# Second expert pass: residual rows loaded one body at a time, and scaling joined with the residual add per expert pair

A Trainium2 kernel in raw Bass, reviewed for correctness before it was run.

## The reference

~~~python
import numpy as np
import jax
import jax.numpy as jnp
def _softmax(x, axis=-1):
    return jax.nn.softmax(x, axis=axis)
def _gelu(x):
    return jax.nn.gelu(x, approximate=True)
def _silu(x):
    return jax.nn.silu(x)
def _sigmoid(x):
    return jax.nn.sigmoid(x)
def _layernorm(x, axis=-1, eps=1e-05):
    m = jnp.mean(x, axis=axis, keepdims=True)
    v = jnp.var(x, axis=axis, keepdims=True)
    return (x - m) / jnp.sqrt(v + eps)
def _scatter_add(tgt, idx, src, axis=0):
    return tgt.at[idx].add(src)
def _segment_sum(src, seg, n):
    return jax.ops.segment_sum(src, seg, n)
kernel_name = 'mk_macaron_d1_jaxref_r8_a82a2f'
def setup_inputs(seed: int=0):
    np.random.seed(seed)
    _w = jnp.asarray
    def _L0_attn_setup():
        import jax, jax.numpy as jnp
        import numpy as np
        DECAY = 0.95
        def smear(x, decay):
            a = jnp.full_like(x, decay)
            def combine(c1, c2):
                a1, b1 = c1
                a2, b2 = c2
                return (a1 * a2, a2 * b1 + b2)
            _, y = jax.lax.associative_scan(combine, (a, x), axis=1)
            return y
        key = jax.random.key(seed)
        ks = jax.random.split(key, 5)
        B, S, E, M = (4, 512, 256, 256)
        x = jax.random.normal(ks[0], (B, S, E), dtype=jnp.float32)
        s = 0.02
        Wv = jax.random.normal(ks[1], (E, M), dtype=jnp.float32) * s
        Wg = jax.random.normal(ks[2], (E, M), dtype=jnp.float32) * s
        bg = jnp.zeros((M,), dtype=jnp.float32)
        Wq = jax.random.normal(ks[3], (E, M), dtype=jnp.float32) * s
        bq = jnp.zeros((M,), dtype=jnp.float32)
        Wo = jax.random.normal(ks[4], (M, E), dtype=jnp.float32) * s
        return {'x': x, 'Wv': Wv, 'Wg': Wg, 'bg': bg, 'Wq': Wq, 'bq': bq, 'Wo': Wo}
    _L0_attn_in = _L0_attn_setup()
    def _L0_ffn_setup():
        import jax, jax.numpy as jnp
        import numpy as np
        B, S, D_IN, D_OUT, E = (4, 128, 256, 256, 32)
        MASK_DENSITY = 0.3
        THRESH = 0.5
        key = jax.random.key(seed)
        k_x, k_w, k_m, k_r = jax.random.split(key, 4)
        x = jax.random.normal(k_x, (B, S, D_IN), dtype=jnp.float32)
        bound = np.sqrt(1.0 / D_IN) * np.sqrt(3.0)
        weight = jax.random.uniform(k_w, (D_OUT, D_IN), minval=-bound, maxval=bound, dtype=jnp.float32)
        scale = jnp.ones((D_OUT,), dtype=jnp.float32)
        expert_masks = (jax.random.uniform(k_m, (E, D_OUT, D_IN)) < MASK_DENSITY).astype(jnp.float32)
        router_w = 0.01 * jax.random.normal(k_r, (E, D_IN), dtype=jnp.float32)
        return {'x': x, 'weight': weight, 'scale': scale, 'expert_masks': expert_masks, 'router_w': router_w}
    _L0_ffn_in = _L0_ffn_setup()
    _d = {'L0_attn_x': _L0_attn_in['x'], 'L0_attn_Wv': _L0_attn_in['Wv'], 'L0_attn_Wg': _L0_attn_in['Wg'], 'L0_attn_bg': _L0_attn_in['bg'], 'L0_attn_Wq': _L0_attn_in['Wq'], 'L0_attn_bq': _L0_attn_in['bq'], 'L0_attn_Wo': _L0_attn_in['Wo'], 'L0_ffn_weight': _L0_ffn_in['weight'], 'L0_ffn_scale': _L0_ffn_in['scale'], 'L0_ffn_expert_masks': _L0_ffn_in['expert_masks'], 'L0_ffn_router_w': _L0_ffn_in['router_w']}
    _x0 = _d['L0_attn_x']
    _d['L0_attn_x'] = jax.random.normal(jax.random.fold_in(jax.random.key(seed), 1), (8, 256, 256), dtype=_x0.dtype)
    del _x0
    return _d
def reference(L0_attn_x, L0_attn_Wv, L0_attn_Wg, L0_attn_bg, L0_attn_Wq, L0_attn_bq, L0_attn_Wo, L0_ffn_weight, L0_ffn_scale, L0_ffn_expert_masks, L0_ffn_router_w):
    def _L0_attn_ref(x, Wv, Wg, bg, Wq, bq, Wo):
        import jax, jax.numpy as jnp
        import numpy as np
        DECAY = 0.95
        def smear(x, decay):
            a = jnp.full_like(x, decay)
            def combine(c1, c2):
                a1, b1 = c1
                a2, b2 = c2
                return (a1 * a2, a2 * b1 + b2)
            _, y = jax.lax.associative_scan(combine, (a, x), axis=1)
            return y
        scale = jnp.float32(np.sqrt(1.0 - DECAY))
        gate = jax.nn.sigmoid(jnp.einsum('bse,em->bsm', x, Wg) + bg)
        store = jnp.einsum('bse,em->bsm', x, Wv) * gate * scale
        mem = smear(store, DECAY)
        que = jax.nn.sigmoid(jnp.einsum('bse,em->bsm', x, Wq) + bq)
        load = mem * que * scale
        return jnp.einsum('bsm,me->bse', load, Wo)
    def _L0_ffn_ref(x, weight, scale, expert_masks, router_w):
        import jax, jax.numpy as jnp
        import numpy as np
        B, S, D_IN, D_OUT, E = (4, 128, 256, 256, 32)
        MASK_DENSITY = 0.3
        THRESH = 0.5
        logits = jnp.einsum('bsd,ed->bse', x, router_w)
        probs = jax.nn.softmax(logits, axis=-1)
        top1_w = jnp.max(probs, axis=-1)
        top1_idx = jnp.argmax(probs, axis=-1)
        w_q = jnp.clip(jnp.round(weight / THRESH), -1.0, 1.0)
        w_scaled = w_q * scale[:, None]
        out0 = jnp.zeros((x.shape[0], x.shape[1], weight.shape[0]), dtype=x.dtype)
        def body(out, inputs):
            e_idx, mask_e = inputs
            y = jnp.einsum('bsi,oi->bso', x, w_scaled * mask_e)
            sel = (top1_idx == e_idx)[..., None]
            out = jnp.where(sel, y * top1_w[..., None], out)
            return (out, None)
        out, _ = jax.lax.scan(body, out0, (jnp.arange(E), expert_masks))
        return out
    x = L0_attn_x
    x = x + 0.5 * _L0_ffn_ref(_layernorm(x, axis=-1), L0_ffn_weight, L0_ffn_scale, L0_ffn_expert_masks, L0_ffn_router_w)
    x = x + _L0_attn_ref(_layernorm(x, axis=-1), L0_attn_Wv, L0_attn_Wg, L0_attn_bg, L0_attn_Wq, L0_attn_bq, L0_attn_Wo)
    x = x + 0.5 * _L0_ffn_ref(_layernorm(x, axis=-1), L0_ffn_weight, L0_ffn_scale, L0_ffn_expert_masks, L0_ffn_router_w)
    return x
_drawn_inputs = setup_inputs
def setup_inputs(seed=0):
    import zlib
    import numpy as np
    out = dict(_drawn_inputs(seed))
    spreads = {'L0_attn_bg': (0.0, 0.8), 'L0_attn_bq': (0.0, 0.8), 'L0_ffn_scale': (1.0, 0.2)}
    factors = {'L0_attn_Wv': 8.0, 'L0_attn_Wg': 8.0, 'L0_attn_Wq': 8.0, 'L0_attn_Wo': 8.0}
    for name, (base, spread) in spreads.items():
        noise = np.random.default_rng([zlib.crc32(name.encode()), seed]).standard_normal(out[name].shape)
        drawn = base * np.exp(spread * noise) if base else spread * noise
        out[name] = jnp.asarray(drawn.astype(out[name].dtype))
    for name, factor in factors.items():
        out[name] = (out[name] * factor).astype(out[name].dtype)
    return out
~~~

## The kernel before

This version passed the check below.

Parts that the change does not touch are left out, as marked.

~~~python
from contextlib import ExitStack
import numpy as np
import concourse.bass as bass
from concourse import mybir
F32 = mybir.dt.float32
F32R = mybir.dt.float32r
BF16 = mybir.dt.bfloat16
I32 = mybir.dt.int32
U32 = mybir.dt.uint32
U16 = mybir.dt.uint16
ALU = mybir.AluOpType
ACT = mybir.ActivationFunctionType
AX = mybir.AxisListType
P = 128
EPS = 1e-5
DECAY = 0.95
THRESH = 0.5
TILES_PER_GROUP = 4
CHUNK = 4
BODY = 2 * CHUNK
AHEAD = 16
def macaron_block(nc, x, wv, wg, bg, wq, bq, wo, weight, scale, masks, router, out):
    B, S, D = x.shape
    E = masks.shape[0]
    TOKENS = B * S
    TILES = TOKENS // P
    J = TILES_PER_GROUP
    GROUPS = TILES // J
    GT = J * P
    SEQS = GT // S
    KC = D // P
    ROUNDS = TOKENS // P
    SKIP = 1 << 16
    CHUNKS = E // CHUNK
    PAIRS = E // 2
    BP = BODY // 2
    GATE = float(np.float32(np.sqrt(1.0 - DECAY))) ** 2 / 4
# ... lines 38 to 41 left out
    W = D + 2
    ROW = (W, W + D)
    xs_dram = [nc.dram_tensor(f"rows_by_expert{L}", (E * P, ROW[L]), F32, kind="Internal").ap() for L in range(2)]
    ys_dram = nc.dram_tensor("results_by_token", (TOKENS, D), F32, kind="Internal").ap()
# ... lines 46 to 48 left out
    LAST_ROW = E * P - 1
    assert 2 * TILES == E
    with ExitStack() as ctx:
        def sb(name, shape, dt=F32):
            return ctx.enter_context(nc.sbuf_tensor(name, shape, dt))
        def psum(name):
            return ctx.enter_context(nc.psum_tensor(name, [P, 512], F32))
        def sem(name):
            return ctx.enter_context(nc.semaphore(name))
# ... lines 58 to 107 left out
        NI = 3 * GROUPS
# ... lines 109 to 131 left out
        XT = [psum("XT0"), psum("XT1")]
        PJ = [psum("PG"), psum("PV"), psum("PQ")]
        O = [psum("O0"), psum("O1")]
        RT = psum("RT")
        LG = [[O[g % 2][:, 0:J * E] for g in range(GROUPS)],
              [(RT if g < 2 else PJ[0])[:, 0:J * E] for g in range(GROUPS)]]
        RK = [[PJ[2][:, 0:J * E]] * GROUPS,
              [RT[:, J * E:2 * J * E] if g < 1 else PJ[2][:, 0:J * E] for g in range(GROUPS)]]
        CN = RT[:, 2 * J * E:2 * J * E + E]
        LOW = RT[:, 2 * J * E + E:2 * J * E + E + 1]
# ... lines 142 to 170 left out
        F, A = [("F", False)] * 2, [("A", True)] * 2
        uses = GROUPS * F + [("E", True)] * PAIRS + A
        XT_EXP = [GROUPS * 2, 0]
        XT_ATT, XT_FFN = [XT_EXP[0] + PAIRS], [[2 * g for g in range(GROUPS)], []]
# ... lines 175 to 185 left out
        LO_EXP = [lo_before(XT_EXP[L]) for L in range(2)]
        Y_CREDIT, W_CREDIT, M_CREDIT = 2, 2, 2
# ... lines 188 to 196 left out
        def _(sp):
            def load_masks(c, b, dst):
                sp.dma_start(dst, mask_rows[:, c * KC * CHUNK:(c + 1) * KC * CHUNK, :]).then_inc(mask_in[b], 16)
            def clear_rows(L, done):
                for c in range(E // BODY):
                    for at, width in ((0, W), (W, D))[0:L + 1]:
                        sp.dma_start(xs_tiles[L][:, c * BODY:(c + 1) * BODY, at:at + width],
                                     ones_f[:, 0:width].unsqueeze(1).to_broadcast([P, BODY, width])).then_inc(done, 16)
            for g in range(GROUPS):
                sp.dma_start(xt[:, tiles(g), :], x_rows[:, tiles(g), :]).then_inc(x_in[g], 16)
# ... lines 207 to 213 left out
            clear_rows(0, cleared)
            for c in range(AHEAD // CHUNK):
                load_masks(c, c, early_masks[c])
            sp.dma_start(scale_b[:, :], scale.partition_broadcast(P)).then_inc(scale_in, 16)
            for k, w in enumerate((wg, wv, wq, wo)):
                sp.dma_start(w_raw[:, k], w.rearrange("(c p) m -> p c m", p=P)).then_inc(att_in, 16)
            def next_masks(c):
                last = c - 1 if c >= AHEAD // CHUNK + 2 else c - AHEAD // CHUNK + 1
                sp.wait_ge(mask_T, CHUNK * last)
                sp.wait_ge(mask_tested, M_CREDIT + CHUNK * last)
                load_masks(c, c % 2, mask_raw[:, c % 2])
            def load_rows(L, c, b):
                sp.dma_start(xs[:, b * CHUNK:(b + 1) * CHUNK, :],
                             xs_tiles[L][:, bass.ds(c * CHUNK, CHUNK), 0:W]).then_inc(xs_in[b], 16)
            def next_rows(L, c, b):
                sp.wait_ge(xt_full, XT_EXP[L] + CHUNK // 2 * (c - 1))
                sp.sem_inc(sp_turns, 1)
                sp.wait_ge(ids_taken, taken(L, c - 1))
                load_rows(L, c, b)
            def rounds(L):
                with sp.If(rounds_needed(sp, L)):
                    v = rd[L]
                    with sp.Fori(0, ROUNDS) as r:
                        with sp.Fori(0, E) as e:
                            n = r * E + e
                            sp.wait_ge(v["scat"], 16 * TILES * (r + 1))
                            sp.sem_inc(sp_turns, 1)
                            sp.wait_ge(v["tile_free"], n + 1)
                            sp.dma_start(xs[:, 0:1, :], xs_tiles[L][:, bass.ds(e, 1), 0:W]).then_inc(v["rows"], 16)
                            if L == 1:
                                sp.dma_start(x_one.unsqueeze(1), xs_tiles[L][:, bass.ds(e, 1), W:W + D]
                                             ).then_inc(v["rows"], 16)
                            sp.dma_start(mask_raw[:, 0, 0:KC, :], mask_rows[:, bass.ds(e * KC, KC), :]
                                         ).then_inc(v["mask"], 16)
                    sp.wait_ge(v["tile_free"], ROUNDS * E + 1)
                    if L == 1:
                        clear_rows(L, v["cleared"])
                        sp.wait_ge(v["cleared"], 2 * 16 * (E // BODY))
            next_masks(AHEAD // CHUNK)
            sp.wait_ge(cleared, 16 * (E // BODY))
            sp.wait_ge(qT_full, 1)
            sp.wait_ge(scattered, 16 * TILES)
            load_rows(0, 0, 0)
            load_rows(0, 1, 1)
            next_masks(AHEAD // CHUNK + 1)
            for c in range(2):
                next_rows(0, c + 2, c)
                next_masks(AHEAD // CHUNK + 2 + c)
            with sp.Fori(1, CHUNKS // 2 - 1) as i:
                for b in range(2):
                    next_rows(0, 2 * i + b + 2, b)
            for b in range(2):
                sp.wait_ge(returned[b], 16 * E // 2)
            rounds(0)
            for g in range(GROUPS):
                sp.dma_start(xf[:, tiles(g), 0:D], ys_tiles[:, tiles(g), :]).then_inc(loaded[g], 16)
            clear_rows(1, cleared)
            rounds(1)
            sp.wait_ge(scattered, 2 * 16 * TILES)
            load_rows(1, 0, 0)
            load_rows(1, 1, 1)
            for i in range(1, E // BODY):
                if i > 1:
                    sp.wait_ge(x_exp_in, 16 * (i - 1))
                experts_ = slice((i if i > 1 else 0) * BODY, (i + 1) * BODY)
                sp.dma_start(x_exp[:, experts_, :], xs_tiles[1][:, experts_, W:W + D]).then_inc(x_exp_in, 16)
                for c in range(2 * i, 2 * i + 2):
                    next_rows(1, c, c % 2)
            for b in range(2):
                sp.wait_ge(returned[b], 16 * E)
        @block.gpsimd
        def _(pool):
            pool.memset(ones_f[:, :], 1.0).then_inc(ones_f_done, 1)
            pool.memset(neg_half[:, :], -0.5).then_inc(neg_half_done, 1)
            pool.wait_ge(ones_f_done, 1)
            pool.affine_select(out=ident[:, :], in_=ones_f[:, 0:P], pattern=[[1, P]], compare_op=ALU.is_equal,
                               fill=0.0, base=0, channel_multiplier=-1).then_inc(ident_done, 1)
            pool.iota(iota_e[:, :], pattern=[[1, E]], base=0, channel_multiplier=0).then_inc(iota_done, 1)
            pool.wait_ge(ones_done, 1)
            pool.affine_select(out=below[:, :], in_=ones[:, :], pattern=[[1, P]], compare_op=ALU.is_gt,
                               fill=0.0, base=0, channel_multiplier=-1).then_inc(below_done, 1)
            pool.wait_ge(neg_half_done, 1)
            def inv_std(kind, n, q):
                pool.wait_ge(ln[kind]["var"], n + 1)
                pool.tensor_tensor(rstd[:, q, :], var_eps[:, q, :], neg_half[:, :], ALU.pow).then_inc(ln[kind]["rstd"], 1)
            def scatter_tile(L, t, done):
                pool.indirect_dma_start(xs_dram[L], bass.IndirectOffsetOnAxis(ap=row[:, t:t + 1], axis=0), tok[:, t, 0:ROW[L]],
                                        None, bounds_check=LAST_ROW, oob_is_err=False).then_inc(done, 16)
            def return_rows(L, b, src, done):
                pool.indirect_dma_start(result_rows[L], bass.IndirectOffsetOnAxis(ap=ids[:, b:b + 1], axis=0), src,
                                        None, bounds_check=TOKENS - 1, oob_is_err=False).then_inc(done, 16)
            def set_ids():
                pool.iota(xf[:, :, D].bitcast(I32), pattern=[[P, TILES]], base=0, channel_multiplier=1).then_inc(ids_set, 1)
                pool.memset(xf[:, :, D + 1:D + 2], 0.0).then_inc(ids_set, 1)
            def scatter(L, g):
                n = L * GROUPS + g
                pool.wait_ge(ids_set, 2)
                if L == 1:
                    pool.wait_ge(cleared, 3 * 16 * (E // BODY))
                    pool.wait_ge(half_done, g + 2)
                    pool.wait_ge(x2_done, 2 * (g + 1))
# ... lines 315 to 318 left out
            def take_ids(i, b):
                if not (isinstance(i, int) and i == 0):
                    pool.wait_ge(returned[b], 16 * CHUNK * i)
                    pool.sem_inc(turns, 1)
                pool.wait_ge(xs_in[b], 16 * (i + 1))
                pool.sem_inc(turns, 1)
                pool.tensor_copy(ids[:, b * CHUNK:(b + 1) * CHUNK],
                                 xs[:, b * CHUNK:(b + 1) * CHUNK, D].bitcast(U32)).then_inc(ids_taken, 1)
            def return_turn(i, last=False):
                for m in range(BP):
                    if m % 2 == 0:
                        pool.wait_ge(ids_taken, 2 * i + m // 2 + 1)
                        pool.sem_inc(turns, 1)
                    pool.wait_ge(y_out, Y_CREDIT + BP * i + m + 1)
                    pool.sem_inc(turns, 1)
                    return_rows(0, 2 * m, ys[:, 2 * m, :], returned[m // 2])
                    if m == 1:
                        take_ids(i, 1)
                    if m == 3 and not last:
                        take_ids(i + 1, 0)
                    return_rows(0, 2 * m + 1, ys[:, 2 * m + 1, :], returned[m // 2])
            def take_ids_and_weights(c):
                pool.wait_ge(xs_in[c % 2], 16 * (CHUNKS // 2 + c // 2 + 1))
                in_xs, of_all = slice(c % 2 * CHUNK, (c % 2 + 1) * CHUNK), slice(c * CHUNK, (c + 1) * CHUNK)
                pool.tensor_copy(ids[:, of_all], xs[:, in_xs, D].bitcast(U32)).then_inc(ids_taken, 1)
                pool.tensor_copy(hw[:, of_all], xs[:, in_xs, D + 1]).then_inc(ids_taken, 1)
            def return_results(L):
                if L == 0:
                    take_ids(0, 0)
                    return_turn(0)
                    with pool.Fori(1, E // BODY - 1) as i:
                        return_turn(i)
                    return_turn(E // BODY - 1, last=True)
                else:
                    for c in range(2):
                        take_ids_and_weights(c)
# ... lines 355 to 395 left out
            for g in range(GROUPS):
                inv_std("F", g, g)
            pool.wait_ge(cleared, 16 * (E // BODY))
            for g in range(GROUPS):
                scatter(0, g)
            return_results(0)
            rounds(0)
            QA = 2 * GROUPS
# ... lines 404 to 419 left out
        def _(act):
# ... lines 421 to 460 left out
            def round_rows(L, q, b):
                act.wait_ge(xt_full, XT_EXP[L] + q + 1)
                act.wait_ge(y_full, PAIRS * L + q - 1 + Y_CREDIT)
                act.copy(xs_hi[:, b, :], XT[b][:, :]).then_inc(xt_out, 1)
            def experts(L):
# ... lines 466 to 542 left out
        def _(dve):
# ... lines 544 to 552 left out
            def norm_bias(kind, n, q):
                dve.wait_ge(ln[kind]["rstd"], n + 1)
                dve.scalar_tensor_tensor(out=nmr[:, q, :], in0=mv[:, q, :, 0], scalar=-1.0, in1=rstd[:, q, :],
                                         op0=ALU.mult, op1=ALU.mult).then_inc(ln[kind]["nmr"], 1)
            def choose(L, g):
                n = L * GROUPS + g
# ... lines 559 to 562 left out
                for j in range(J):
                    dve.scalar_tensor_tensor(out=cand[:, j, :], in0=lg[:, j, :], scalar=top[:, g * J + j:g * J + j + 1],
                                             in1=prefer[:, :], op0=ALU.is_equal, op1=ALU.mult).then_inc(lg_read, 1)
                dve.tensor_tensor(lm[:, tiles(g), :], lg, top[:, tiles(g)].unsqueeze(2).to_broadcast([P, J, E]),
                                  ALU.subtract).then_inc(lg_read, 1)
# ... lines 568 to 570 left out
                dve.tensor_tensor(hot[:, tiles(g), :], cand[:, :, :],
                                  best[:, :].unsqueeze(2).to_broadcast([P, J, E]), ALU.is_equal).then_inc(hot_done, 1)
                dve.tensor_scalar(limit[:, tiles(g)], best[:, :], -float(P), float((E + 1) * P), ALU.mult,
                                  ALU.add).then_inc(limit_done, 1)
            def number(L, g):
                n = L * GROUPS + g
                dve.wait_ge(rk_ready, n + 1)
                dve.tensor_tensor(pos[:, :, :], hot[:, tiles(g), :], RK[L][g].rearrange("p (j e) -> p j e", j=J),
                                  ALU.mult).then_inc(pos_done, 1)
                dve.wait_ge(pos_done, n + 1)
                dve.tensor_reduce(slot[:, tiles(g)], pos[:, :, :], AX.X, ALU.add).then_inc(slot_done, 1)
# ... lines 582 to 586 left out
                dve.scalar_tensor_tensor(out=row[:, tiles(g)], in0=late[:, tiles(g)], scalar=float(SKIP),
                                         in1=slot[:, tiles(g)], op0=ALU.mult, op1=ALU.add).then_inc(row_done, 1)
            def too_many(L):
                dve.wait_ge(cn_ready, L + 1)
# ... lines 591 to 602 left out
            def rounds(L):
                with dve.If(rounds_needed(dve, L)):
                    v = rd[L]
                    with dve.Fori(0, ROUNDS) as r:
                        dve.tensor_tensor(late[:, :], slot[:, :], limit[:, :], ALU.is_ge).then_inc(v["edge"], 1)
                        dve.scalar_tensor_tensor(out=early[:, :], in0=slot[:, :], scalar=float(P), in1=limit[:, :],
# ... lines 609 to 613 left out
                        dve.scalar_tensor_tensor(out=row[:, :], in0=late[:, :], scalar=float(SKIP), in1=slot[:, :],
                                                 op0=ALU.mult, op1=ALU.add).then_inc(v["row"], 1)
                        dve.wait_ge(v["row"], r + 1)
                        dve.tensor_scalar(slot[:, :], slot[:, :], -float(P), None, ALU.add).then_inc(v["cur"], 1)
                        with dve.Fori(0, E) as e:
                            n = r * E + e
                            dve.wait_ge(v["T"], n + 1)
                            dve.tensor_tensor(w_one[:, :, :], PJ[0][:, :].rearrange("p (k o) -> p k o", k=KC),
                                              w_qT[:, :, :], ALU.mult).then_inc(v["w"], 1)
                            dve.wait_ge(v["y"], n + 1)
                            dve.wait_ge(v["tile_free"], n + 1)
                            dve.tensor_tensor(ys[:, 0, :], O[0][:, 0:D], scale_b[:, :], ALU.mult
                                              ).then_inc(v["yread" if L == 1 else "yout"], 1)
                            if L == 1:
                                dve.wait_ge(v["yread"], n + 1)
                                dve.scalar_tensor_tensor(out=ys[:, 0, :], in0=ys[:, 0, :], scalar=xs[:, 0, D + 1:D + 2],
                                                         in1=x_one, op0=ALU.mult, op1=ALU.add).then_inc(v["yout"], 1)
                        dve.wait_ge(v["cur"], r + 1)
                    dve.wait_ge(v["row_free"], ROUNDS + 1)
            def top_weights(k, groups, dst):
                dve.wait_ge(exp_done, k + 1)
                dve.tensor_reduce(esum[:, groups], lm[:, groups, :], AX.X, ALU.add).then_inc(esum_done, 1)
                dve.wait_ge(esum_done, k + 1)
                dve.reciprocal(prob[:, groups], esum[:, groups]).then_inc(prob_done, 1)
                dve.wait_ge(prob_done, k + 1)
                dve.tensor_scalar(dst, prob[:, groups], 0.5, None, ALU.mult).then_inc(half_done, 1)
            def top_weights_group(g):
                top_weights(g + 1, tiles(g), xf[:, tiles(g), D + 1])
            def build_weight(e, b):
                dve.wait_ge(mask_T, e + 1)
                dve.tensor_tensor(w_exp[:, bass.ds(e, 1), :, :].rearrange("p a k o -> p (a k) o"),
                                  PJ[b][:, :].rearrange("p (k o) -> p k o", k=KC), w_qT[:, :, :],
                                  ALU.mult).then_inc(w_ready, 1)
            def low_rows(L, q, b):
                dve.wait_ge(xt_out, XT_EXP[L] + q + 1)
                dve.tensor_tensor(xs_lo[:, b, :], XT[b][:, :],
                                  xs_hi[:, b, :], ALU.subtract).then_inc(xt_lo, 1)
            def scale_results(L, q, m):
                dve.wait_ge(y_full, Y_CREDIT + PAIRS * L + q + 1)
                dve.tensor_tensor(ys[:, 2 * m:2 * m + 2, :], O[m % 2][:, :].rearrange("p (e d) -> p e d", e=2),
                                  scale_b[:, :].unsqueeze(1).to_broadcast([P, 2, D]), ALU.mult
                                  ).then_inc(y_read if L == 1 else y_out, 1)
            def add_residuals(i, m):
                q = BP * i + m
                if m == 0:
                    dve.wait_ge(x_exp_in, 16 if isinstance(i, int) and i == 0 else 16 * i)
                if m % 2 == 0:
                    dve.wait_ge(ids_taken, taken(1, 2 * i + m // 2 + 1))
                dve.wait_ge(y_read, Y_CREDIT + q + 1)
                for s in range(2):
                    x_e = x_exp[:, bass.ds(2 * q + s, 1), :].rearrange("p a d -> p (a d)")
                    dve.scalar_tensor_tensor(out=x_e, in0=ys[:, 2 * m + s, :], scalar=hw[:, bass.ds(2 * q + s, 1)],
                                             in1=x_e, op0=ALU.mult, op1=ALU.add).then_inc(y_final, 1)
            def expert_turn(L, i, masks, first=False, last=False):
                for m in range(BP):
                    q = BP * i + m
                    if not (last and m == BP - 1):
                        low_rows(L, q + 1, (m + 1) % 2)
                    if masks:
                        for k in range(2):
                            build_weight(AHEAD + 2 * q + k, k)
                    if m % 2 == 0 and L == 0 and not first:
                        dve.wait_ge(returned[m // 2], 16 * CHUNK * i)
                    scale_results(L, q, m)
                    if L == 1 and m > 0:
                        add_residuals(i, m - 1)
                if L == 1:
                    add_residuals(i, BP - 1)
            def experts(L):
                low_rows(L, 0, 0)
                if L == 0:
                    expert_turn(L, 0, True, first=True)
                    with dve.Fori(1, AHEAD // BODY) as i:
                        expert_turn(L, i, True)
                else:
                    expert_turn(L, 0, False)
                with dve.Fori(AHEAD // BODY if L == 0 else 1, E // BODY - 1) as i:
                    expert_turn(L, i, False)
                expert_turn(L, E // BODY - 1, False, last=True)
            def add_ffn(g):
                dve.wait_ge(loaded[g], 16)
                dve.wait_ge(half_done, 1)
                for j in range(J):
                    t = g * J + j
                    dve.scalar_tensor_tensor(out=xt[:, t, :], in0=xf[:, t, 0:D], scalar=half_w[:, t:t + 1],
                                             in1=xt[:, t, :], op0=ALU.mult, op1=ALU.add).then_inc(x1_done, 1)
            def add_and_norm_mem(g):
                add_ffn(g)
                dve.wait_ge(x1_done, J * (g + 1))
                norm_stats("A", g, 2 * GROUPS + g, g)
            def low_mem(g):
                for h in range(2):
                    c = slice(h * 2 * P, (h + 1) * 2 * P)
                    dve.wait_ge(xt_out, XT_ATT[g] + h + 1)
                    dve.tensor_tensor(xa_lo[:, g % 2, :, c].rearrange("p k (j c) -> p k j c", j=2),
                                      XT[h][:, :].rearrange("p (j k c) -> p k j c", j=2, k=KC),
                                      xa_hi[:, g % 2, :, c].rearrange("p k (j c) -> p k j c", j=2),
                                      ALU.subtract).then_inc(xt_lo, 1)
            def memory(g, c):
                n = KC * g + c
                dve.wait_ge(tg_done, n + 1)
                dve.wait_ge(pv_ready, n + 1)
                dve.scalar_tensor_tensor(out=store[:, c, :], in0=tanh_g[:, c, :], scalar=1.0,
                                         in1=PJ[1][:, 0:GT], op0=ALU.add, op1=ALU.mult).then_inc(st_done, 1)
                dve.wait_ge(st_done, n + 1)
                for h in range(SEQS):
                    s = slice(h * S, (h + 1) * S)
                    dve.tensor_tensor_scan(mem[:, c, s], decay[:, :], store[:, c, s], 0.0, ALU.mult,
                                           ALU.add).then_inc(mem_done, 1)
                dve.wait_ge(tq_done, n + 1)
                dve.wait_ge(mem_done, SEQS * (n + 1))
                if g > 0:
                    dve.wait_ge(ld_lo_done, KC * g)
                dve.scalar_tensor_tensor(out=load[:, c, :], in0=tanh_q[:, c, :], scalar=1.0, in1=mem[:, c, :],
                                         op0=ALU.add, op1=ALU.mult).then_inc(ld_done, 1)
            def add_mem_and_norm(g):
                for h in range(2):
                    t = slice(g * J + 2 * h, g * J + 2 * h + 2)
                    dve.wait_ge(o_ready, 2 * g + h + 1)
                    dve.tensor_tensor(xt[:, t, :], xt[:, t, :], O[h][:, :].rearrange("p (j d) -> p j d", j=2),
                                      ALU.add).then_inc(x2_done, 1)
                dve.wait_ge(x2_done, 2 * (g + 1))
                norm_stats("F", GROUPS + g, GROUPS + g, g)
            dve.memset(ones[:, :], 1.0).then_inc(ones_done, 1)
            dve.memset(decay[:, :], DECAY).then_inc(consts_done, 1)
            dve.wait_ge(iota_done, 1)
            dve.tensor_copy(expert[:, :], iota_e[:, :]).then_inc(consts_done, 1)
            dve.tensor_scalar(prefer[:, :], iota_e[:, :], -1.0, float(E), ALU.mult, ALU.add).then_inc(consts_done, 1)
            dve.sem_inc(w_ready, W_CREDIT)
            dve.sem_inc(y_out, Y_CREDIT)
            dve.sem_inc(y_read, Y_CREDIT)
            for g in range(GROUPS):
                dve.wait_ge(x_in[g], 16)
                norm_stats("F", g, g, g)
                if g == 1:
                    dve.wait_ge(small_T, 1)
                    dve.tensor_copy(rT[:, :, :], PJ[0][:, 0:KC * E].rearrange("p (k e) -> p k e", k=KC)
                                    ).then_inc(small_ready, 1)
                if g > 0:
                    norm_bias("F", g - 1, g - 1)
            dve.wait_ge(w_in, 16)
            dve.tensor_scalar(w_low, w_nat, -THRESH / 2, None, ALU.is_lt).then_inc(low_done, 1)
            norm_bias("F", GROUPS - 1, GROUPS - 1)
            dve.wait_ge(low_done, 1)
            dve.scalar_tensor_tensor(out=w_low, in0=w_nat, scalar=THRESH / 2, in1=w_low, op0=ALU.is_gt,
                                     op1=ALU.subtract).then_inc(quant_done, 1)
            dve.wait_ge(consts_done, 3)
            for g in range(GROUPS):
                choose(0, g)
                if g == 1:
                    dve.wait_ge(qT_full, 1)
                    dve.tensor_copy(w_qT[:, :, :], PJ[0][:, :].rearrange("p (k o) -> p k o", k=KC)).then_inc(qT_ready, 1)
                    dve.wait_ge(small_T, 2)
                    dve.tensor_scalar(half_b[:, :], PJ[1][:, 0:4], 0.5, None, ALU.mult).then_inc(small_ready, 1)
                number(0, g)
            for e in range(AHEAD):
                build_weight(e, e % 2)
            too_many(0)
            dve.wait_ge(att_in, 64)
            dve.tensor_scalar(w_raw[:, 3], w_raw[:, 3], GATE, None, ALU.mult).then_inc(wo_scaled, 1)
            dve.wait_ge(scale_in, 16)
            dve.wait_ge(mask_tested, M_CREDIT + AHEAD)
            experts(0)
            masks_have_low_bits()
            set_flag(0)
            top_weights(0, slice(0, TILES), half_w[:, :])
            dve.wait_ge(w_hi_done, 1)
            dve.tensor_tensor(w_lo[:, :, :, :], w_raw, w_hi[:, :, :, :], ALU.subtract).then_inc(w_lo_done, 1)
# ... lines 782 to 817 left out
        def _(pe):
# ... lines 819 to 834 left out
            def logits(L, g):
                n = L * GROUPS + g
                if L == 0 and g > 1:
                    pe.wait_ge(lg_read, (J + 1) * (n - 1))
                if L == 1 and g < 2:
                    pe.wait_ge(lg_read, (J + 1) * n)
                    pe.wait_ge(low_f_done, 1)
                    pe.wait_ge(pos_done, n)
                if L == 1 and g >= 2:
                    pe.wait_ge(tg_done, KC * GROUPS)
                if L == 1 and g == 3:
                    pe.wait_ge(lg_read, (J + 1) * n)
                for j in range(J):
# ... lines 848 to 852 left out
            def ranks_before(L, g):
                n = L * GROUPS + g
                if n > 0:
                    pe.wait_ge(pos_done, n)
                if L == 1 and g < 1:
                    pe.wait_ge(lg_read, (J + 1) * (n + 1))
                if L == 1 and g >= 1:
                    pe.wait_ge(tq_done, KC * GROUPS)
                if g > 0:
                    pe.wait_ge(hot_done, n)
                rk = RK[L][g].rearrange("p (j e) -> p j e", j=J)
                pe.matmul(rk, ones[:, :], expert[:, :].unsqueeze(1).to_broadcast([P, J, E]), start=True, stop=False)
                for t in range(g * J):
                    pe.matmul(rk, ones[:, :], hot[:, t:t + 1, :].to_broadcast([P, J, E]), start=False, stop=False)
            def ranks(L, g):
                n = L * GROUPS + g
                pe.wait_ge(hot_done, n + 1)
                rk = RK[L][g].rearrange("p (j e) -> p j e", j=J)
                for j in range(J - 1):
                    pe.matmul(rk[:, j + 1:J, :], ones[:, :],
                              hot[:, g * J + j:g * J + j + 1, :].to_broadcast([P, J - 1 - j, E]), start=False, stop=False)
                pe.matmul(rk, below[:, :], hot[:, tiles(g), :], start=False, stop=True).then_inc(rk_ready, 1)
            def counts(L):
                pe.wait_ge(lg_read, (J + 1) * GROUPS * (L + 1))
# ... lines 877 to 881 left out
                pe.wait_ge(w_ready, e - 1 + W_CREDIT)
                for c in range(KC):
                    for k in range(KC):
                        at = k * D + c * P
                        ins = pe.transpose(PJ[b][:, at:at + P],
                                           masks[:, KC * m + c, k * P:(k + 1) * P],
                                           ident[:, :])
                ins.then_inc(mask_T, 1)
            def rows_transposes(L, q, m):
                b = m % 2
                if isinstance(q, int) and q < 2:
                    pe.wait_ge(xt_out, XT_EXP[L] + q - 1)
                    if lo_before(XT_EXP[L] + q - 1) > 0:
                        pe.wait_ge(xt_lo, lo_before(XT_EXP[L] + q - 1))
                else:
                    pe.wait_ge(xt_lo, LO_EXP[L] + q - 1)
                for s in range(2):
                    for k in range(KC):
                        at = (s * KC + k) * P
                        ins = pe.transpose(XT[b][:, at:at + P], xs[:, 2 * m + s, k * P:(k + 1) * P], ident[:, :])
                ins.then_inc(xt_full, 1)
            def product(L, q, m):
                b = m % 2
                pe.wait_ge(xt_lo, LO_EXP[L] + q + 1)
                pe.wait_ge(y_read if L == 1 else y_out, q - 1 + Y_CREDIT)
                for s in range(2):
                    for k in range(KC):
                        for n, part in enumerate((xs_hi, xs_lo)):
                            ins = pe.matmul(O[b][:, s * D:(s + 1) * D], part[:, b, (s * KC + k) * P:(s * KC + k + 1) * P],
                                            w_exp[:, bass.ds(2 * q + s, 1), k, :].rearrange("p a o -> p (a o)"),
                                            start=(k == 0 and n == 0), stop=(k == KC - 1 and n == 1))
                ins.then_inc(y_full, 1)
            def expert_turn(L, i, masks, last=False):
                for m in range(BP):
                    q = BP * i + m
                    if m == 1:
                        pe.wait_ge(xs_in[1], 16 * (CHUNKS // 2 * L + i + 1))
                    if m == BP - 1 and not last:
                        pe.wait_ge(xs_in[0], 16 * (CHUNKS // 2 * L + i + 2))
                    if not (last and m == BP - 1):
                        rows_transposes(L, q + 1, (m + 1) % BP)
                    if masks:
                        if m % 2 == 0:
                            pe.wait_ge(mask_in[m // 2], 16 * (i + 2))
                        for k in range(2):
                            mask_transposes(AHEAD + 2 * q + k, k, mask_raw[:, m // 2], 2 * (m % 2) + k)
                    product(L, q, m)
            def experts(L):
                pe.wait_ge(xs_in[0], 16 * (CHUNKS // 2 * L + 1))
                rows_transposes(L, 0, 0)
                if L == 0:
                    pe.wait_ge(w_ready, AHEAD + W_CREDIT)
                    with pe.Fori(0, AHEAD // BODY) as i:
                        expert_turn(L, i, True)
                    pe.wait_ge(w_ready, E + W_CREDIT)
                with pe.Fori((1 - L) * AHEAD // BODY, E // BODY - 1) as i:
                    expert_turn(L, i, False)
                expert_turn(L, E // BODY - 1, False, last=True)
            def rounds(L):
                with pe.If(rounds_needed(pe, L)):
                    v = rd[L]
                    if L == 0:
                        pe.wait_ge(y_out, PAIRS + Y_CREDIT)
                    else:
                        pe.wait_ge(x2_done, 2 * GROUPS)
                        pe.wait_ge(xt_out, XT_EXP[1])
                    with pe.Fori(0, ROUNDS * E) as n:
                        pe.wait_ge(v["rows"], 16 * (L + 1) * (n + 1))
                        for k in range(KC):
# ... lines 951 to 964 left out
            def project(g, c):
                pe.wait_ge(xt_out, XT_ATT[g] + 2)
                n = KC * g + c
                m = slice(c * P, (c + 1) * P)
                for w, ready, free in ((0, pg_ready, tg_done), (1, pv_ready, st_done), (2, pq_ready, tq_done)):
                    if n > 0:
                        pe.wait_ge(free, n)
                    for a, (wx, xx) in enumerate(((w_hi, xa_hi), (w_lo, xa_hi), (w_hi, xa_lo))):
                        if w == 0 and a == 2:
                            pe.wait_ge(xt_lo, lo_before(XT_ATT[g] + 2))
                        for k in range(KC):
                            ins = pe.matmul(PJ[w][:, 0:GT], wx[:, w, k, m], xx[:, g % 2, k, :],
                                            start=(k == 0 and a == 0), stop=(k == KC - 1 and a == 2))
                    ins.then_inc(ready, 1)
            def out_project(g):
# ... lines 980 to 1033 left out
            pe.wait_ge(w_lo_done, 1)
            pe.wait_ge(y_out, PAIRS + Y_CREDIT)
            transpose_mem(0)
            for i in range(GROUPS + 2):
# ... lines 1038 to 1060 left out
_INS = ["L0_attn_x", "L0_attn_Wv", "L0_attn_Wg", "L0_attn_bg", "L0_attn_Wq", "L0_attn_bq", "L0_attn_Wo",
        "L0_ffn_weight", "L0_ffn_scale", "L0_ffn_expert_masks", "L0_ffn_router_w"]
def kernel(**inputs):
# ... lines 1064 to 1067 left out
    for name in _INS:
        a = np.ascontiguousarray(inputs[name])
        arrays[f"in_{name}"] = a
        args.append(nc.dram_tensor(f"in_{name}", a.shape, mybir.dt.from_np(a.dtype), kind="ExternalInput").ap())
    x = arrays["in_L0_attn_x"]
    out = nc.dram_tensor("out_x", x.shape, F32, kind="ExternalOutput").ap()
# ... lines 1074 to 1077 left out
~~~

## The change

In the second feed-forward layer, the residual rows in `x_exp` are now loaded in four equal parts, one per body of eight experts, each after the first issued between the two row loads of its body. The Vector engine finishes each pair at once: it scales the two halves of the PSUM bank with separate instructions and then adds each half's residual, where it used to run the residual one pair behind. `y_read` therefore counts halves instead of pairs, with a doubled credit. All bodies now share one wait formula, so the first no longer has to be unrolled.

~~~diff
--- before.py
+++ after.py
@@ -271,15 +271,16 @@
             rounds(1)
             sp.wait_ge(scattered, 2 * 16 * TILES)
             load_rows(1, 0, 0)
             load_rows(1, 1, 1)
-            for i in range(1, E // BODY):
-                if i > 1:
-                    sp.wait_ge(x_exp_in, 16 * (i - 1))
-                experts_ = slice((i if i > 1 else 0) * BODY, (i + 1) * BODY)
-                sp.dma_start(x_exp[:, experts_, :], xs_tiles[1][:, experts_, W:W + D]).then_inc(x_exp_in, 16)
-                for c in range(2 * i, 2 * i + 2):
-                    next_rows(1, c, c % 2)
+            for i in range(E // BODY):
+                if i > 0:
+                    next_rows(1, 2 * i, 0)
+                    sp.wait_ge(x_exp_in, 16 * i)
+                sp.dma_start(x_exp[:, i * BODY:(i + 1) * BODY, :],
+                             xs_tiles[1][:, i * BODY:(i + 1) * BODY, W:W + D]).then_inc(x_exp_in, 16)
+                if i > 0:
+                    next_rows(1, 2 * i + 1, 1)
             for b in range(2):
                 sp.wait_ge(returned[b], 16 * E)
         @block.gpsimd
         def _(pool):
@@ -647,21 +648,24 @@
             def low_rows(L, q, b):
                 dve.wait_ge(xt_out, XT_EXP[L] + q + 1)
                 dve.tensor_tensor(xs_lo[:, b, :], XT[b][:, :],
                                   xs_hi[:, b, :], ALU.subtract).then_inc(xt_lo, 1)
-            def scale_results(L, q, m):
-                dve.wait_ge(y_full, Y_CREDIT + PAIRS * L + q + 1)
+            def scale_results(q, m):
+                dve.wait_ge(y_full, Y_CREDIT + q + 1)
                 dve.tensor_tensor(ys[:, 2 * m:2 * m + 2, :], O[m % 2][:, :].rearrange("p (e d) -> p e d", e=2),
-                                  scale_b[:, :].unsqueeze(1).to_broadcast([P, 2, D]), ALU.mult
-                                  ).then_inc(y_read if L == 1 else y_out, 1)
-            def add_residuals(i, m):
+                                  scale_b[:, :].unsqueeze(1).to_broadcast([P, 2, D]), ALU.mult).then_inc(y_out, 1)
+            def finish_results(i, m):
                 q = BP * i + m
+                dve.wait_ge(y_full, Y_CREDIT + PAIRS + q + 1)
+                for s in range(2):
+                    dve.tensor_tensor(ys[:, 2 * m + s, :], O[m % 2][:, s * D:(s + 1) * D], scale_b[:, :], ALU.mult
+                                      ).then_inc(y_read, 1)
                 if m == 0:
-                    dve.wait_ge(x_exp_in, 16 if isinstance(i, int) and i == 0 else 16 * i)
+                    dve.wait_ge(x_exp_in, 16 * (i + 1))
                 if m % 2 == 0:
                     dve.wait_ge(ids_taken, taken(1, 2 * i + m // 2 + 1))
-                dve.wait_ge(y_read, Y_CREDIT + q + 1)
                 for s in range(2):
+                    dve.wait_ge(y_read, 2 * (Y_CREDIT + q) + s + 1)
                     x_e = x_exp[:, bass.ds(2 * q + s, 1), :].rearrange("p a d -> p (a d)")
                     dve.scalar_tensor_tensor(out=x_e, in0=ys[:, 2 * m + s, :], scalar=hw[:, bass.ds(2 * q + s, 1)],
                                              in1=x_e, op0=ALU.mult, op1=ALU.add).then_inc(y_final, 1)
             def expert_turn(L, i, masks, first=False, last=False):
@@ -673,22 +677,19 @@
                         for k in range(2):
                             build_weight(AHEAD + 2 * q + k, k)
                     if m % 2 == 0 and L == 0 and not first:
                         dve.wait_ge(returned[m // 2], 16 * CHUNK * i)
-                    scale_results(L, q, m)
-                    if L == 1 and m > 0:
-                        add_residuals(i, m - 1)
-                if L == 1:
-                    add_residuals(i, BP - 1)
+                    if L == 0:
+                        scale_results(q, m)
+                    else:
+                        finish_results(i, m)
             def experts(L):
                 low_rows(L, 0, 0)
                 if L == 0:
                     expert_turn(L, 0, True, first=True)
                     with dve.Fori(1, AHEAD // BODY) as i:
                         expert_turn(L, i, True)
-                else:
-                    expert_turn(L, 0, False)
-                with dve.Fori(AHEAD // BODY if L == 0 else 1, E // BODY - 1) as i:
+                with dve.Fori((1 - L) * AHEAD // BODY, E // BODY - 1) as i:
                     expert_turn(L, i, False)
                 expert_turn(L, E // BODY - 1, False, last=True)
             def add_ffn(g):
                 dve.wait_ge(loaded[g], 16)
@@ -740,9 +741,9 @@
             dve.tensor_copy(expert[:, :], iota_e[:, :]).then_inc(consts_done, 1)
             dve.tensor_scalar(prefer[:, :], iota_e[:, :], -1.0, float(E), ALU.mult, ALU.add).then_inc(consts_done, 1)
             dve.sem_inc(w_ready, W_CREDIT)
             dve.sem_inc(y_out, Y_CREDIT)
-            dve.sem_inc(y_read, Y_CREDIT)
+            dve.sem_inc(y_read, 2 * Y_CREDIT)
             for g in range(GROUPS):
                 dve.wait_ge(x_in[g], 16)
                 norm_stats("F", g, g, g)
                 if g == 1:
@@ -902,9 +903,12 @@
                 ins.then_inc(xt_full, 1)
             def product(L, q, m):
                 b = m % 2
                 pe.wait_ge(xt_lo, LO_EXP[L] + q + 1)
-                pe.wait_ge(y_read if L == 1 else y_out, q - 1 + Y_CREDIT)
+                if L == 0:
+                    pe.wait_ge(y_out, Y_CREDIT + q - 1)
+                else:
+                    pe.wait_ge(y_read, 2 * (Y_CREDIT + q - 1))
                 for s in range(2):
                     for k in range(KC):
                         for n, part in enumerate((xs_hi, xs_lo)):
                             ins = pe.matmul(O[b][:, s * D:(s + 1) * D], part[:, b, (s * KC + k) * P:(s * KC + k + 1) * P],
~~~

## The check

The check is the build for the chip, then a run in the instruction-level simulator with its race detector on. The run must end, and the outputs must be finite and agree with the reference within bounds. The ways it can end:

A. it passes
B. a data race: two accesses to the same memory (SBUF, PSUM or DRAM) that nothing orders, a PSUM bank conflict among them
C. a semaphore race: a wait that different increments can meet, or an increment or clear that is not ordered with a wait and can change what the wait sees
D. deadlock or hang: instructions wait on each other for ever, whether the build finds the cycle, the simulator stops, or the run times out
E. NaN or inf turns up in an output or on the way
F. wrong values: finite, but they differ from the reference by more than the check allows
G. a read of memory that was never written or still holds another tile's data, or an access out of bounds
H. the build refuses the kernel: no space, an operand or instruction that the hardware rules do not allow, or a check of the builder such as low-precision accumulation
I. the chip stops the program with an error

## The review, before the run

The numbers are E=32, BODY=8, BP=4, PAIRS=16, CHUNKS=8, AHEAD=16 and Y_CREDIT=2. The second layer therefore has four bodies of four pairs.

**`y_read` counts.** The credit is `dve.sem_inc(y_read, 2 * Y_CREDIT)`, which is 4. Each pair adds 2, one per half.
- In `product`, pair q overwrites `O[q % 2]`, last read for pair q-2. It waits for `2 * (Y_CREDIT + q - 1)` = 2q+2.
- For q=0 and q=1 that is 2 and 4, which the credit covers. For q=2 it is 6, reached only when both halves of pair 0 have been read. For q=15 it is 32 = 4 + 2·14, so pairs 0 to 13 are done.
- The Trainium skill's PSUM page calls two engines on one bank and quadrant a collision. The Vector engine reads one O bank while the PE fills the other, and the wait covers both half reads before reuse.
- The visible waits on `y_read` are all rescaled. The rounds use a separate `v["yread"]`, and the first layer keeps `y_out`.

**`ys` read after write.** The Trainium skill's VectorE page says program order alone does not make this safe on one engine. The code waits for `2 * (Y_CREDIT + q) + s + 1`. For q=0 that is 5 for half 0 and 6 for half 1, exactly the increments of the two multiplies. A `ys` slot is rewritten four pairs later, behind the `y_full` wait of that later pair, as before.

**`x_exp_in`.** SP issues four loads of 16 counts. Before load i it executes `sp.wait_ge(x_exp_in, 16 * i)`, so two loads never share the count in flight. The Vector engine waits for `16 * (i + 1)` at m=0 of body i, giving 16, 32, 48 and 64. The slices cover experts 0–7 through 24–31 once each. Load 0 is issued at the same point as the old first load and the rest no earlier, so any earlier owner of that memory is no less protected.

**Deadlock.** This place deserves the least trust, because residual q now precedes `low_rows(q+2)` on the Vector engine.
- Residual 4i needs load i, which follows `next_rows(1, 2 * i, 0)`. That call needs 4i-2 pairs transposed (0 to 4i-3) and the ids of chunks up to 2i-2.
- Transposing pair 4i-3 needs low rows only up to 4i-5, which are long done.
- At m=2, residual 4i+2 needs the ids of chunk 2i+1. `next_rows(1, 2 * i + 1, 1)` asks for pairs 0 to 4i-1 transposed and chunks up to 2i-1 taken.
- Both are met by earlier Vector work. If Pool holds back an id copy until earlier `y_final` counts arrive, those residuals are also earlier in Vector order, and their order is unchanged.
- `low_rows(q+1)` still comes before the results of q, so the PE can transpose ahead.

**`xs` reuse.** Each `next_rows` still waits for the transposes and the id copies of the chunk that used the half two loads earlier. `xs_in` counts are unchanged.

**`hw` and `ids`.** `taken(1, 2 * i + m // 2 + 1)` is waited for at m=0 and m=2, before the first `hw` read of each chunk. `y_final` still gets two increments per pair in expert order, so Pool's return counts hold.

**Loop trips.** `(1 - L) * AHEAD // BODY` is 2 for layer 0 and 0 for layer 1. Layer 0 runs 0, then 1, then 2, then 3. Layer 1 runs 0–2, then 3. The PE already uses this expression. `16 * (i + 1)` and `2 * (...)` are register expressions of kinds already in use.

**Shapes and numerics.** `O[m % 2][:, s * D:(s + 1) * D]` is [128, 256], matching `scale_b` and the `ys` slot. The arithmetic per element is the same.

What remains is a wait on `y_read` or `x_exp_in` in unseen lines, or register pressure from the additional waits in the loop.

A 0.89, B 0.03, C 0.02, D 0.03, E 0.003, F 0.01, G 0.005, H 0.01, I 0.002

Forecast: A

## The result

The version passed the check.

## Which parts matter

Each of these was run through the same check:

- the change without its part at lines 275 to 281 (from `for i in range(1, E // BODY):`) of the kernel before: deadlocked ("DeadlockException: Deadlock detected! / simulate(): machine quiescent with 5 timeline(s) still parked — deadlock: /   core 0 I-1015: parked on SemWait { wait: SyncWait { sync_type: semaphore, id: 178, ant_name: Some("y_final"), wait_mode: sem_ge_imm, wait_value: Some(25), wait_reg: None }, receive_overhead_ns: 8 }")
- the change without its part at lines 906 to 906 (from `pe.wait_ge(y_read if L == 1 else y_out, q - 1 + Y_CREDIT)`) of the kernel before: passed the check

## Why

The counts use E=32, BODY=8, BP=4, PAIRS=16 and Y_CREDIT=2, so the second layer runs four bodies of four pairs.

**Residual loads and their waits.** SP now makes one load per body, four in all, each adding 16 to `x_exp_in`. The Vector engine waits for `16 * (i + 1)`, which gives 16, 32, 48 and 64. SP's own `sp.wait_ge(x_exp_in, 16 * i)` keeps one such load in flight at a time, so each multiple of 16 stands for a landed load.

The run without the SP part decides how tightly the two sides are bound. The old loop loads experts 0–15 at once and then two more bodies: three loads, 48 counts.

In Vector order, body 3 at m=0 holds the `y_full` wait, the two multiplies, the wait for 64, and then the residuals that increment `y_final`. Bodies 0 to 2 give 24 increments. The 25th is the first residual of body 3, which stands behind a wait that 48 can never meet.

The tool message shows exactly that: `Some("y_final"), wait_mode: sem_ge_imm, wait_value: Some(25)`. The code of that waiter is left out, and the other four parked timelines are not named. The opposite mix, new loads with the old Vector wait `16 * i`, would let body 1 read rows not yet ordered after their load (not run).

**No circular wait in the new order.** Load i follows `next_rows(1, 2 * i, 0)` on SP. That asks for 4i-2 transposed pairs, none of which needs a residual of body i. The second `next_rows` of the trip stands after the load and asks for 4i pairs, also earlier work. The passing run agrees.

**PSUM banks `O`.** `product` for pair q overwrites the bank that pair q-2 filled. Its wait `2 * (Y_CREDIT + q - 1)` is 2q+2, met when both halves of pair q-2 have been read.

The run with the old PE wait passed all the same. There the wait is q+1 against a count that starts at 4 and grows by 2 per pair. At q=2 it asks for 3, already present; at q=15 it asks for 16, present after six pairs rather than fourteen.

Another chain therefore carries the order, and it can be read in the code:
- The second residual of pair q-2 waits on the Vector engine for `2 * (Y_CREDIT + q) + s + 1`, which with q-2 and s=1 is also 2q+2.
- `low_rows` for pair q comes after that residual on the same engine, and it increments `xt_lo`.
- The PE waits for `pe.wait_ge(xt_lo, LO_EXP[L] + q + 1)` before the product.

The new PE wait is thus right but redundant for q≥2; for q=0 and 1 the credit meets it in either form.

**`ys` between multiply and residual.** For pair 0 the residual waits are 5 and 6, the counts left by the two multiplies on top of the credit of 4. With the credit left at `Y_CREDIT`, the count would stop at 4 and the Vector engine would wait for 5 for ever (not run). With the old residual wait `Y_CREDIT + q + 1`, pair 0 would ask for 3 and pass at once, leaving the read of `ys` unordered (not run).

**What is not settled.** No run drops the credit part, the residual waits or the loop merge alone. The code that waits on `y_final`, part of the Pool code of the second layer and the body of `taken` are left out, so their agreement rests on the pass. No timing is shown.

## On a chip

The simulator pass does not show a run on a chip: the Trainium skill's PSUM page says that two engines on one bank and quadrant at once raise an error and can give wrong data. By the code, in the second layer's expert loop the PE's overwrite of an `O` bank for q≥2 is ordered after the Vector reads of pair q-2 by two chains, `y_read` and `xt_lo`; no chip run is shown.

## The review in hindsight

The forecast was right. The deciding steps were the counts: four loads of 16 against waits of 16, 32, 48 and 64, and the deadlock trace through `next_rows`. The run without the SP part confirms that the number of loads is what the last body depends on.

One thing was left unsaid, without harm. On the `O` banks the review wrote "the wait covers both half reads before reuse", which is true of the PE's `y_read` wait; it did not add that a second chain orders the same accesses. The run with the old, far weaker wait also passed.

The review already held the fact that explains this: "residual q now precedes `low_rows(q+2)` on the Vector engine". It used that only to look for a cycle. Joined with the residual's own `y_read` wait and the PE's `xt_lo` wait at the head of `product`, it shows that for q≥2 the bank is ordered twice.

## What to carry to other kernels

When a change alters how many transfers feed a semaphore, compute the producer's final total and the consumer's last wait together: 48 against 64 stopped the run with only one side changed. When a semaphore's unit changes, recompute the credit and every wait in the new unit. A pass with a weaker wait does not show that wait to be right by itself; look for the other chain that orders the same accesses, since a later reordering can remove it.
